# A change to a kernel

A Trainium2 kernel in raw Bass. Each change is traced through the code before it is run; then its result is given, and at the end why.

## The inputs

The reference program's inputs, by name, type and shape:

~~~text
x: float32 [12500, 128]
src: int32 [200000]
dst: int32 [200000]
edge_attr_9: float32 [200000, 9]
edge_weight: float32 [200000]
L0_gnn_Wq1: float32 [128, 128]
L0_gnn_bq1: float32 [128]
L0_gnn_Wk1: float32 [128, 128]
L0_gnn_bk1: float32 [128]
L0_gnn_Wv1: float32 [128, 128]
L0_gnn_bv1: float32 [128]
L0_gnn_We1: float32 [1, 128]
L0_gnn_Ws1: float32 [128, 128]
L0_gnn_bs1: float32 [128]
L0_gnn_Wq2: float32 [128, 128]
L0_gnn_bq2: float32 [128]
L0_gnn_Wk2: float32 [128, 128]
L0_gnn_bk2: float32 [128]
L0_gnn_Wv2: float32 [128, 128]
L0_gnn_bv2: float32 [128]
L0_gnn_We2: float32 [1, 128]
L0_gnn_Ws2: float32 [128, 128]
L0_gnn_bs2: float32 [128]
L1_gnn_w0: float32 [32, 1, 32]
L1_gnn_w1: float32 [32, 1, 32]
L1_gnn_w2: float32 [32, 1, 32]
L1_gnn_w3: float32 [32, 1, 32]
L1_gnn_w4: float32 [32, 1, 32]
~~~

## The kernel

This version passes the check below. Parts that the changes do not touch are left out, as marked.

~~~python
from contextlib import ExitStack
from math import factorial
import numpy as np
import concourse.bass as bass
from concourse import mybir
ALU = mybir.AluOpType
ACT = mybir.ActivationFunctionType
AX = mybir.AxisListType
F32 = mybir.dt.float32
BF16 = mybir.dt.bfloat16
I32 = mybir.dt.int32
P = 128
D = 128
H = 4
# ... lines 15 to 21 stand in the diff
MW = 352
NCOEF = 13
BIG = 1e38
KEY = 1e33
EPS = 1e-5
SCALE = float(1.0 / np.sqrt(np.float32(CH)))
CLAMPED = "the block numbers are clamped to 0 .. blocks - 1 where they are made"
def ceil_div(a, b):
    return (a + b - 1) // b
def sizes(n_nodes, n_edges):
    nb = ceil_div(n_nodes, P)
    nt = ceil_div(n_edges, C * P)
    groups = ceil_div(nt + nb - 1, NCH)
    groups += groups % 2
    return nb + nb % 2, nt, groups, ceil_div(groups * NCH, P)
def blocks_per_batch(nbe):
    return max(k for k in range(1, 8) if nbe % (2 * k) == 0 and nbe // k >= 6)
def wigner_112():
    def ratio(a, b):
        return float(a) / float(b)
    def coeff(j1, m1, j2, m2, j3, m3):
        vmin = int(max(-j1 + j2 + m3, -j1 + m1, 0))
        vmax = int(min(j2 + j3 + m1, j3 - j1 + j2, j3 + m3))
        f = lambda n: factorial(round(n))
        c = ((2.0 * j3 + 1.0) * ratio(f(j3 + j1 - j2) * f(j3 - j1 + j2) * f(j1 + j2 - j3) * f(j3 + m3) * f(j3 - m3),
                                         f(j1 + j2 + j3 + 1) * f(j1 - m1) * f(j1 + m1) * f(j2 - m2) * f(j2 + m2))) ** 0.5
        s = 0
        for v in range(vmin, vmax + 1):
            s += (-1) ** (v + j2 + m2) * ratio(f(j2 + j3 + m1 - v) * f(j1 - m1 + v),
                                                  f(v) * f(j3 - j1 + j2 - v) * f(j3 + m3 - v) * f(v + j1 - j2 - m3))
        return float(c * s)
    def basis(l):
        q = np.zeros((2 * l + 1, 2 * l + 1), dtype=np.complex128)
        for m in range(-l, 0):
            q[l + m, l + abs(m)] = 1 / np.sqrt(2)
            q[l + m, l - abs(m)] = -1j / np.sqrt(2)
        q[l, l] = 1
        for m in range(1, l + 1):
            q[l + m, l + abs(m)] = (-1) ** m / np.sqrt(2)
            q[l + m, l - abs(m)] = 1j * (-1) ** m / np.sqrt(2)
# ... lines 62 to 69 left out
def build(nc, x_p, src_t, dst_t, dlast, ew_t, attr_t, weights, out):
    n_rows = x_p.shape[0]
    n_nodes = weights["n_nodes"]
    n_edges = weights["n_edges"]
    NBE, NT, G, NBLK = sizes(n_nodes, n_edges)
# ... lines 75 to 77 left out
        return nc.dram_tensor(name, shape, dt, kind="Internal").ap()
# ... lines 79 to 87 left out
    with ExitStack() as top:
        def sem(name):
            return top.enter_context(nc.semaphore(name))
# ... lines 91 to 94 left out
        step_tables(nc, sem, locals())
        att = attention_sems(sem)
        with ExitStack() as mid:
# ... lines 98 to 101 left out
            node_phase(nc, sem, env, 0)
            attention_pass(nc, env, 0)
            node_phase(nc, sem, env, 1)
            attention_pass(nc, env, 1)
            node_phase(nc, sem, env, 2)
        with ExitStack() as mid:
            mtab = mid.enter_context(nc.sbuf_tensor("mtab", [P, NBE * MW], F32))
            env = dict(locals())
            message_pass(nc, sem, env)
            final_phase(nc, sem, env)
def step_tables(nc, sem, env):
# ... lines 113 to 121 left out
    with ExitStack() as c:
# ... lines 123 to 155 left out
        consts = sem("pre_consts"); consts0 = sem("pre_consts0"); dl_in = sem("pre_last"); cd = sem("pre_calc")
        bt = sem("pre_bt"); br = sem("pre_br"); bout = sem("pre_bout")
        gat = [sem(f"pre_gather{q}") for q in range(2)]
        rf = sem("pre_rowsf"); tr = sem("pre_tr"); ev = sem("pre_ev")
        atc = sem("pre_attr"); coz = sem("pre_coef"); tw = sem("pre_two")
        st = [sem(f"pre_store{q}") for q in range(2)]
# ... lines 162 to 165 left out
        def _(pool):
# ... lines 167 to 174 left out
            for k in range(NBLK):
                if k >= 2:
                    pool.wait_ge(tr, C * (k - 1))
# ... lines 178 to 198 left out
        def _(pe):
# ... lines 200 to 204 left out
            for k in range(NBLK):
                q = k % 2
                pe.wait_ge(rf, 3 * (k + 1))
                for r in range(C):
# ... lines 209 to 220 left out
                    last.then_inc(tr, 1)
        @block.scalar
        def _(act):
            for n in range(NBLK * C):
                k, r = n // C, n % C
                act.wait_ge(tr, n + 1)
# ... lines 227 to 233 left out
        def _(dve):
# ... lines 235 to 263 left out
            for k in range(NBLK):
                q = k % 2
                dve.wait_ge(gat[q], 64 * (k // 2 + 1))
                if k:
                    dve.wait_ge(tr, C * k)
# ... lines 269 to 275 left out
                for r in range(C):
                    dve.wait_ge(tr, C * k + r + 1)
# ... lines 278 to 299 left out
def node_phase(nc, sem, env, kind):
# ... lines 301 to 303 left out
    W = env["weights"]
# ... lines 305 to 307 left out
    with ExitStack() as c:
        def sb(nm, shape, dt=F32):
            return c.enter_context(nc.sbuf_tensor(name + nm, shape, dt))
        we_o = sb("we_o", [P, D]) if kind else None
        if kind < 2:
            we_q = sb("we_q", [P, D])
            wqe = sb("wqe", [P, D + H])
            bqe = sb("bqe", [P, D + H])
            w3 = sb("w3", [P, 3 * D])
            b3 = sb("b3", [P, 3 * D])
            wt = sb("wt", [P, 2, D])
            hT = sb("hT", [P, 2, D])
            kvs = sb("kvs", [P, 2, KB, 3 * D])
            pT = c.enter_context(nc.psum_tensor(name + "pT", [P, 2, 512], F32))
            pq = c.enter_context(nc.psum_tensor(name + "pq", [P, 2, 512], F32))
            pk = c.enter_context(nc.psum_tensor(name + "pk", [P, 2, 512], F32))
        if kind != 1:
            xin = sb("xin", [P, 2, KB, D])
            stat = sb("stat", [P, 2, KB, 6])
            mv = sb("mv", [P, 2, KB, 2])
            sd = sb("sd", [P, 2, KB])
            rs = sb("rs", [P, 2, KB])
            nb = sb("nb", [P, 2, KB])
        if kind:
            sin = sb("sin", [P, 2, KB, D])
            den = sb("den", [P, KB, H])
            rec = sb("rec", [P, KB, H])
            pwr = sb("pwr", [P, KB, H])
            t1 = sb("t1", [P, KB, D])
            t2 = sb("t2", [P, KB, D])
            t3 = sb("t3", [P, KB, D])
# ... lines 339 to 349 stand in the diff
        k_aggr = min(max(1, (KB - 1) // 3), KB - 1)
        k_norm = min(k_aggr + 3, KB - 1)
        loads = {0: 1, 1: 1, 2: 2}[kind]
        block = c.enter_context(nc.Block())
        def rows(ap, m, q):
            return ap[bass.ds((2 * m + q) * (KB * P), KB * P), :].rearrange("(k p) n -> p k n", p=P)
        def done(m, q, k):
            return (2 * m + q) * KB + (k + 1)
        def following(m, q):
            return (m, 1) if q == 0 else (m + 1, 0)
        def whole(eng, batch):
            batch(0, 0, 0, False)
            batch(0, 1, 1, False)
            with eng.Fori(1, HB - 1) as m:
                batch(m, 0, 2, False)
                batch(m, 1, 2, False)
            batch(HB - 1, 0, 2, False)
            batch(HB - 1, 1, 2, True)
        @block.sync
        def _(sp):
            if kind < 2:
                l = kind + 1
                def row(ap):
                    return ap.rearrange("(a n) -> a n", a=1).partition_broadcast(P)
                sp.dma_start(wqe[:, 0:D], W[f"Wq{l}"]).then_inc(wl, 16)
                sp.dma_start(bqe[:, 0:D], row(W[f"bq{l}"])).then_inc(wl, 16)
                for i, k in enumerate("kvs"):
                    sp.dma_start(w3[:, i * D:(i + 1) * D], W[f"W{k}{l}"]).then_inc(wl, 16)
                    sp.dma_start(b3[:, i * D:(i + 1) * D], row(W[f"b{k}{l}"])).then_inc(wl, 16)
                sp.dma_start(we_q[:, :], W[f"We{l}"].partition_broadcast(P)).then_inc(wl, 16)
            if kind > 0:
                sp.dma_start(we_o[:, :], W[f"We{kind}"].partition_broadcast(P)).then_inc(wl, 16)
            def batch(m, q, n, last):
                if n == 2:
                    sp.wait_ge(hr, done(m - 1, q, KB - 1))
                    sp.nop(nofuse=True)
                if kind != 1:
                    sp.dma_start(xin[:, q, :, :], rows(env["x_p"], m, q)).then_inc(xl[q], 16)
                if kind > 0:
                    sp.dma_start(sin[:, q, :, :], rows(env["skip_d"][kind - 1], m, q)).then_inc(xl[q], 16)
            whole(sp, batch)
        @block.gpsimd
        def _(pool):
            def batch(m, q, n, last):
                if kind < 2:
                    pool.wait_ge(kd, done(m, q, KB - 1))
                    pool.nop(nofuse=True)
                    pool.dma_start(rows(env["kv_d"][kind], m, q), kvs[:, q, :, 0:2 * D]).then_inc(st[q], 16)
                    pool.dma_start(rows(env["skip_d"][kind], m, q), kvs[:, q, :, 2 * D:3 * D]).then_inc(st[q], 16)
                else:
                    pool.wait_ge(hr, done(m, q, KB - 1))
# ... lines 401 to 407 left out
        def _(pe):
            if kind == 2:
                return
            def turn(m, q, k, first):
                i = (q * KB + k) % 2
                pe.wait_ge(hr, done(m, q, k))
                if not first:
                    pe.wait_ge(hs, done(m, q, k - 2))
                pe.transpose(pT[:, i, 0:D], h[:, q, k, :], ident[:, :]).then_inc(tt, 1)
            def project(m, q, k, first):
                i = (q * KB + k) % 2
                pe.wait_ge(hs, done(m, q, k))
                if not first:
                    pe.wait_ge(qd, done(m, q, k - 2))
                pe.matmul(pk[:, i, 0:3 * D], hT[:, i, :], w3[:, :], start=True, stop=True)
                pe.matmul(pq[:, i, 0:D + H], hT[:, i, :], wqe[:, :], start=True, stop=True).then_inc(mm, 1)
            def batch(m, q, n, last):
                for k in range(KB):
                    if k + 1 < KB:
                        turn(m, q, k + 1, n == 0 and k == 0)
                    elif not last:
                        turn(*following(m, q), 0, n == 0 and KB == 1)
                    project(m, q, k, n * KB + k < 2)
            pe.wait_ge(wx, 4)
            turn(0, 0, 0, True)
            whole(pe, batch)
        def deviations(act, m, q):
            act.wait_ge(ch, (2 * m + q) * per + (N_ROWS + N_STAT))
            act.activation(sd[:, q, :], mv[:, q, :, 1], ACT.Sqrt, bias=eps[:, 0:1]).then_inc(sq, 1)
        def normalise(act, m, q, n):
            act.wait_ge(ch, (2 * m + q) * per + per)
            if kind == 0 and n == 2:
                act.wait_ge(tt, done(m - 1, q, KB - 1))
            if kind == 2 and n == 2:
                act.wait_ge(st[q], m * 32)
            for k in range(KB):
                s, b = rs[:, q, k:k + 1], nb[:, q, k:k + 1]
                if kind == 0:
                    act.activation(h[:, q, k, :], xin[:, q, k, :], ACT.Relu, scale=s, bias=b).then_inc(hr, 1)
                else:
                    act.activation(h[:, q, k, 0:MUL], x1[:, q, k, 0:MUL], ACT.Relu, scale=s, bias=b)
                    act.activation(h[:, q, k, MUL:D].rearrange("p (i u) -> p i u", i=3),
                                   x1[:, q, k, MUL:D].rearrange("p (u i) -> p i u", i=3), ACT.Relu,
# ... lines 451 to 457 stand in the diff
                    normalise(act, m, q, n)
                    return
                for k in range(KB):
                    if kind == 0 and k == k_norm and not last:
                        deviations(act, *following(m, q))
                    i = (q * KB + k) % 2
                    act.wait_ge(tt, done(m, q, k))
                    if n * KB + k >= 2:
                        act.wait_ge(mm, done(m, q, k - 2))
                    act.activation(hT[:, i, :], pT[:, i, 0:D], ACT.Copy).then_inc(hs, 1)
                if kind == 0 and not last:
                    normalise(act, *following(m, q), min(n + 1, 2))
            if kind == 0:
                deviations(act, 0, 0)
                normalise(act, 0, 0, 0)
# ... lines 473 to 479 stand in the diff
                dve.tensor_tensor(wt[:, 1, :], bqe[:, 0:D], we_q[:, :], ALU.mult).then_inc(wx, 1)
                dve.wait_ge(wx, 2)
                dve.tensor_reduce(wqe[:, D:D + H], wt[:, 0, :].rearrange("p (h c) -> p h c", h=H), AX.X, ALU.add).then_inc(wx, 1)
                dve.tensor_reduce(bqe[:, D:D + H], wt[:, 1, :].rearrange("p (h c) -> p h c", h=H), AX.X, ALU.add).then_inc(wx, 1)
                dve.wait_ge(wx, 4)
            def heads(ap):
                return ap.rearrange("p k (h c) -> p k h c", h=H)
            def steps(m, q, n):
                def after(k):
                    dve.wait_ge(ch, (2 * m + q) * per + k)
                def tab(col, w):
                    return otab[:, bass.ds((2 * m + q) * (KB * OW), KB * OW)].rearrange("p (k w) -> p k w", w=OW)[:, :, col:col + w]
                def denominators():
                    dve.wait_ge(xl[q], (m + 1) * (16 * loads))
                    if n:
                        after(0)
                    dve.tensor_scalar(den[:, :, :], tab(D, H), 1e-30, None, ALU.max).then_inc(ch, 1)
                def reciprocals():
                    after(1)
                    dve.reciprocal(rec[:, :, :], den[:, :, :]).then_inc(ch, 1)
                def weight_sums():
                    after(2)
                    dve.tensor_tensor(pwr[:, :, :], tab(D + H, H), rec[:, :, :], ALU.mult).then_inc(ch, 1)
                def v_part():
                    r4 = rec[:, :, :].unsqueeze(3).to_broadcast((P, KB, H, CH))
                    dve.tensor_tensor(heads(t1[:, :, :]), heads(tab(0, D)), r4, ALU.mult).then_inc(ch, 1)
                def e_part():
                    after(3)
# ... lines 508 to 510 left out
                def both():
                    after(5)
                    if kind == 1 and n:
                        dve.wait_ge(hr, (2 * m + q) * KB)
                    dve.tensor_tensor(t3[:, :, :], t1[:, :, :], t2[:, :, :], ALU.add).then_inc(ch, 1)
                def with_skip():
                    after(6)
                    if kind == 1:
                        if n == 2:
                            dve.wait_ge(tt, done(m - 1, q, KB - 1))
                        dve.tensor_tensor(h[:, q, :, :], t3[:, :, :], sin[:, q, :, :], ALU.add).then_inc(hr, KB)
# ... lines 522 to 528 left out
                def stats():
                    if kind == 0:
                        dve.wait_ge(xl[q], (m + 1) * (16 * loads))
# ... lines 532 to 543 left out
                def inverse():
                    dve.wait_ge(sq, 2 * m + (q + 1))
# ... lines 546 to 556 left out
            def evacuate(m, q, k, n):
                i = (q * KB + k) % 2
                dve.wait_ge(mm, done(m, q, k))
                if k == 0 and n == 2:
                    dve.wait_ge(st[q], m * 32)
                dve.tensor_tensor(kvs[:, q, k, :], pk[:, i, 0:3 * D], b3[:, :], ALU.add).then_inc(kd, 1)
                dve.tensor_tensor(qtab[:, bass.ds(((2 * m + q) * KB + k) * QW, D + H)], pq[:, i, 0:D + H], bqe[:, :],
                                  ALU.add).then_inc(qd, 1)
# ... lines 565 to 567 left out
                        step()
                    return
                ahead = [] if last else steps(*following(m, q), min(n + 1, 2))
                for k in range(KB):
                    for place, step in ahead:
                        if place == k:
                            step()
                    evacuate(m, q, k, n)
            if kind < 2:
                for _, step in steps(0, 0, 0):
                    step()
            whole(dve, batch)
            if kind < 2:
                dve.memset(otab[:, :], 0.0)
def attention_sems(sem):
    names = ("oh", "ohT", "ohTc", "qmm", "prod", "qwe", "red", "al1", "alpha", "d4", "aT", "dTs", "pen", "scan1",
             "rowsT", "rw", "rowv", "cr", "fe", "fac", "cols", "cin", "scan2", "mx", "mT", "da", "p", "pp", "pw",
             "ohf", "vp", "vals", "agg", "oadd", "facps", "facn", "resc", "init")
    s = {k: sem("a_" + k) for k in names}
    for k in ("idx", "dl", "bA", "w", "bB"):
        s["ld_" + k] = [sem(f"a_ld_{k}{q}") for q in range(2)]
    s["kv"] = [[sem(f"a_kv{q}_{c}") for c in range(NCH)] for q in range(2)]
    return s
def attention_pass(nc, env, L):
    G, SP = env["G"], env["SP"]
    ident, ident_b, iota_b = env["ident"], env["ident_b"], env["iota_b"]
    qtab, otab = env["qtab"], env["otab"]
    S = env["att"]
    kv_d = env["kv_d"][L]
# ... lines 597 to 603 stand in the diff
        def psum(nm, shape, dt=F32):
            return c.enter_context(nc.psum_tensor(name + nm, shape, dt))
        kv = sb("kv", [P, 2 * T, 2 * D])
        idx = sb("idx", [P, 2 * T], I32)
        dl = sb("dl", [P, 2, T])
        wq = sb("wq", [P, 2, T])
        bA = sb("bA", [1, 2 * NCH], I32)
        bB = sb("bB", [1, 2 * NCH], I32)
        oh = sb("oh", [P, 2 * T, P], BF16)
        ohT = sb("ohT", [P, 2, C, P])
        ohf = sb("ohf", [P, 2, C, P])
        vals = sb("vals", [P, 2, C, OW])
        prod = sb("prod", [P, C, D])
        alpha = sb("alpha", [P, 2, H, T])
        qw = sb("qw", [P, 2, H, T])
        tmp = sb("tmp", [P, H, T])
        d4 = sb("d4", [P, H, T])
        pp = sb("pp", [P, 2, T, 2 * H])
        dTs = sb("dTs", [R4, P])
        pen = sb("pen", [R4, P + 1])
        f1 = sb("f1", [R4, P])
        b1 = sb("b1", [R4, P])
        cin = sb("cin", [R4, 2])
        mx = sb("mx", [R4, P])
        rw = sb("rw", [1, 4, H, T])
        fx = sb("fx", [1, H, T + 1])
        lx = sb("lx", [1, H, T + 1])
        dlx = sb("dlx", [1, T + 1])
        pc = sb("pc", [1, T])
# ... lines 633 to 678 left out
        def summed(m, q, ch, g):
            if ch >= LAG:
                return (*prev(m, q), ch - LAG) if 1 <= g <= G else None
            return (*prev(m, q, 2), ch - LAG + NCH) if 2 <= g <= G + 1 else None
# ... lines 683 to 740 left out
                gathers(m, 1, False)
        @block.tensor
        def _(pe):
            def turn_onehot(m, q, ch):
                pe.wait_ge(S["oh"], done(m, q, NCH, ch + 1))
                for r in range(C):
                    last = pe.transpose(ohT_ps[:, r * P:(r + 1) * P], oh[:, q * T + ch * C + r, :], ident_b[:, :])
                last.then_inc(S["ohT"], 1)
            def q_rows(m, q, ch):
                if ch == 0:
                    pe.wait_ge(S["ld_bA"][q], nth(m, 16))
                    pe.nop(nofuse=True)
                col = nc.values_load(bA[0:1, q * NCH + ch:q * NCH + ch + 1], engines=(mybir.EngineType.PE,), min_val=0,
                                     max_val=(env["NBE"] - 1) * QW, skip_runtime_bounds_check_because=CLAMPED)
                pe.wait_ge(S["ohTc"], done(m, q, NCH, ch + 1))
                for r in range(C):
                    last = pe.matmul(q_ps[:, ch % 2, r * QW:r * QW + D + H], ohT[:, ch % 2, r, :],
                                     qtab[:, bass.ds(col, D + H)], start=True, stop=True)
                last.then_inc(S["qmm"], 1)
            def sums(m, q, ch):
                pe.wait_ge(S["vp"], done(m, q, NCH, ch + 1))
                pe.wait_ge(S["vals"], done(m, q, NCH, ch + 1))
                for r in range(C):
                    last = pe.matmul(agg[:, ch % 2, 0:OW], ohf[:, ch % 2, r, :], vals[:, ch % 2, r, :],
                                     start=(r == 0), stop=(r == C - 1))
                last.then_inc(S["agg"], 1)
            def turn(m, q, g):
                hm, hq = prev(m, q)
                chain = 1 <= g <= G
# ... lines 770 to 795 stand in the diff
                    if g < G and ahead(m, q, ch, 2, g):
                        turn_onehot(*ahead(m, q, ch, 2, g))
                    if summed(m, q, ch, g):
                        sums(*summed(m, q, ch, g))
            turn_onehot(0, 0, 0)
            pe.wait_ge(S["ohTc"], done(0, 0, NCH, 1))
            turn_onehot(0, 0, 1)
            q_rows(0, 0, 0)
            turns(pe, turn)
        @block.scalar
        def _(act):
            def copy_ohT(m, q, ch):
                act.wait_ge(S["ohT"], done(m, q, NCH, ch + 1))
                if not early(m, q, ch):
                    cm, cq = (m, q) if ch >= 2 else prev(m, q)
                    act.wait_ge(S["qmm"], done(cm, cq, NCH, (ch - 2) % NCH + 1))
                act.activation(ohT[:, ch % 2, :, :].rearrange("p r n -> p (r n)"), ohT_ps[:, 0:C * P],
                               ACT.Copy).then_inc(S["ohTc"], 1)
            def onehots_32(m, q, u):
                if not early(m, q, u):
                    cm, cq = (m, q) if u >= 2 else prev(m, q)
                    act.wait_ge(S["agg"], done(cm, cq, NCH, (u - 2) % NCH + 1))
                act.activation(ohf[:, u % 2, :, :], oh[:, q * T + u * C:q * T + (u + 1) * C, :],
                               ACT.Copy).then_inc(S["ohf"], 1)
            def weights_in(m, q, u):
                if u == 0:
                    act.wait_ge(S["pw"], done(m, q, 1, 1))
                act.activation(vals[:, u % 2, :, D:OW], pp[:, q, u * C:(u + 1) * C, :], ACT.Copy).then_inc(S["vp"], 1)
            def turn(m, q, g):
                hm, hq = prev(m, q)
                chain = 1 <= g <= G
                for ch in range(NCH):
                    if g < G:
                        if ch == 0 and g >= 2:
                            pm, pq = prev(m, q, 2)
                            act.wait_ge(S["alpha"], done(pm, pq, 1, 1))
                        act.wait_ge(S["prod"], done(m, q, NCH, ch + 1))
# ... lines 833 to 846 stand in the diff
                        act.activation(fe[0:1, :], dm[0:1, :], ACT.Exp, scale=SCALE).then_inc(S["fe"], 1)
                    if chain and ch == LAG:
                        weights_in(hm, hq, 0)
                    nxt = summed(m, q, ch + 1, g) if ch + 1 < NCH else \
                        summed(*((m, 1) if q == 0 else (m + 1, 0)), 0, g + 1)
                    if nxt:
                        onehots_32(*nxt)
                        if nxt[2]:
# ... lines 855 to 861 stand in the diff
                                       scale=SCALE).then_inc(S["pp"], 1)
            copy_ohT(0, 0, 0)
            copy_ohT(0, 0, 1)
            turns(act, turn)
        @block.vector
        def _(dve):
            def onehots(m, q, ch):
                if ch == 0:
                    dve.wait_ge(S["ld_dl"][q], nth(m, 16))
                if not (isinstance(m, int) and m == 0):
                    pm, pq = prev(m, q, 2)
                    dve.wait_ge(S["ohf"], done(pm, pq, NCH, ch + 1))
                for r in range(C):
                    s = ch * C + r
                    last = dve.tensor_scalar(oh[:, q * T + s, :], iota_b[:, :], dl[:, q, s:s + 1], None, ALU.is_equal)
                last.then_inc(S["oh"], 1)
            def products(m, q, ch):
                if not (isinstance(m, int) and m == 0 and q == 0 and ch == 0):
                    cm, cq = (m, q) if ch else prev(m, q)
                    dve.wait_ge(S["red"], done(cm, cq, NCH, (ch - 1) % NCH + 1))
                dve.wait_ge(S["kv"][q][ch], nth(m, 16 * C))
                dve.wait_ge(S["qmm"], done(m, q, NCH, ch + 1))
                s = q * T + ch * C
                dve.tensor_tensor(prod[:, :, :], kv[:, s:s + C, 0:D],
                                  q_ps[:, ch % 2, 0:C * QW].rearrange("p (r w) -> p r w", w=QW)[:, :, 0:D],
                                  ALU.mult).then_inc(S["prod"], 1)
            def reduces(m, q, ch):
                dve.wait_ge(S["prod"], done(m, q, NCH, ch + 1))
                dve.tensor_reduce(alpha[:, q, :, ch * C:(ch + 1) * C].rearrange("p h r -> p r h"),
# ... lines 891 to 922 left out
            def row_keys(m, q):
                dve.wait_ge(S["dTs"], done(m, q, 1, 1))
                dve.tensor_tensor(pen[:, 1:P], dTs[:, 0:P - 1], dTs[:, 1:P], ALU.subtract).then_inc(S["pen"], 1)
            def row_scans(m, q):
# ... lines 927 to 967 left out
            def full_scans(m, q):
                dve.wait_ge(S["cin"], done(m, q, 1, 1))
                dve.tensor_tensor_scan(f1[:, :], pen[:, 0:P], aT_ps, cin[:, 0:1], ALU.add, ALU.max).then_inc(S["scan2"], 1)
                dve.tensor_tensor_scan(b1[:, ::-1], pen[:, P:0:-1], aT_ps[:, ::-1], cin[:, 1:2], ALU.add,
                                       ALU.max).then_inc(S["scan2"], 1)
            def maxima(m, q):
                dve.wait_ge(S["scan2"], done(m, q, 2, 2))
                dve.tensor_tensor(mx[:, :], f1[:, :], b1[:, :], ALU.max).then_inc(S["mx"], 1)
                dve.wait_ge(S["fe"], done(m, q, 1, 1))
                dve.tensor_scalar(fac[0:1, :], fe[0:1, :], -1.0, None, ALU.add).then_inc(S["fac"], 1)
            def below_max(m, q):
                dve.wait_ge(S["mT"], done(m, q, 1, 1))
                dve.tensor_tensor(tmp[:, :, :].rearrange("p h t -> p (h t)"), alpha[:, q, :, :].rearrange("p h t -> p (h t)"),
                                  mT_ps, ALU.subtract).then_inc(S["da"], 1)
            def times_weight(m, q):
                dve.wait_ge(S["ld_bB"][q], nth(m, 16))
                dve.wait_ge(S["pp"], done(m, q, 1, 1))
                wb = wq[:, q, :].unsqueeze(2).to_broadcast((P, T, H))
                dve.tensor_tensor(pp[:, q, :, H:2 * H], pp[:, q, :, 0:H], wb, ALU.mult).then_inc(S["pw"], 1)
            def factor(m, q):
                dve.wait_ge(S["facps"], done(m, q, 1, 1))
                dve.tensor_scalar(facn[:, :], fac_ps, 1.0, None, ALU.add).then_inc(S["facn"], 1)
            def rescale(m, q, col):
                dve.wait_ge(S["facn"], done(m, q, 1, 1))
                if before(m, q, 0):
                    pm, pq, _ = before(m, q, 0)
                    dve.wait_ge(S["oadd"], done(pm, pq, NCH, NCH))
                ov = otab[:, bass.ds(col, D)].rearrange("p (h c) -> p h c", h=H)
# ... lines 996 to 1004 stand in the diff
                    if 1 <= g <= G:
                        for piece in places.get((ch, place), ()):
                            if isinstance(piece, int):
                                carries(hm, hq, piece)
                            else:
                                piece(hm, hq)
                for ch in range(NCH):
                    now = summed(m, q, ch, g)
                    was = before(*now) if now else None
                    if g < G:
                        products(m, q, ch)
                    chain(ch, 1)
                    if was:
                        col = block_column(*was)
                    if now and now[2] == 0:
                        col0 = block_column(*now)
                    if g < G and ahead(m, q, ch, 2, g):
                        onehots(*ahead(m, q, ch, 2, g))
                    chain(ch, 2)
                    if now:
                        weighted(*now)
                    chain(ch, 3)
                    if g < G:
                        reduces(m, q, ch)
                    chain(ch, 4)
                    if was:
                        add_sums(*was, col)
                    chain(ch, 5)
# ... lines 1033 to 1049 left out
def message_pass(nc, sem, env):
    G, NBE = env["G"], env["NBE"]
    iota_b = env["iota_b"]
    mtab = env["mtab"]
    with ExitStack() as c:
# ... lines 1055 to 1070 left out
        ld = [sem(f"m_ld{q}") for q in range(2)]
        li = [sem(f"m_li{q}") for q in range(2)]
        hs = env["att"]["kv"]
        earlier = 2 * (G // 2) * 16 * C
        cs = sem("m_coef"); sq = sem("m_apart"); a0 = sem("m_a0"); a1 = sem("m_a1"); pr = sem("m_prod")
        p01 = sem("m_first_two"); rd = sem("m_vec"); ag = sem("m_agg_s"); ad = sem("m_add"); z = sem("m_zero")
# ... lines 1077 to 1110 left out
        def _(pool):
            def group(m, q, n):
                for ch in range(NCH):
                    if n == 2:
                        pm, pq = prev(m, q, 2)
                        pool.wait_ge(rd, done(pm, pq, NCH, ch + 1))
                        pool.wait_ge(a0, done(pm, pq, NCH, ch + 1))
                    if ch == 0:
                        pool.wait_ge(li[q], m * 16 + 16)
                    pool.nop(nofuse=True)
                    for r in range(C):
                        s = q * T + ch * C + r
                        pool.indirect_dma_start(
                            out=hv[:, s, :], out_offset=None, in_=env["h_d"],
                            in_offset=bass.IndirectOffsetOnAxis(ap=idx[:, s:s + 1], axis=0)).then_inc(hs[q][ch], 16)
            whole(pool, group)
        @block.scalar
        def _(act):
            act.wait_ge(z, 1)
            def group(m, q, n):
                act.wait_ge(ld[q], m * 48 + 48)
                if n == 2:
                    pm, pq = prev(m, q, 2)
                    act.wait_ge(rd, done(pm, pq, NCH, NCH))
                act.activation(co_ps[:, q, 0:T * NCOEF], co[:, q, :, :].rearrange("p t k -> p (t k)"),
                               ACT.Copy).then_inc(cs, 1)
                for ch in range(NCH):
                    if n or ch >= 2:
                        act.wait_ge(ag, done(*back(m, q, ch)[:2], NCH, back(m, q, ch)[2]))
                    for r in range(C):
# ... lines 1141 to 1147 stand in the diff
                    act.wait_ge(sq, done(m, q, NCH, ch + 1))
                    act.activation(oh[:, ch % 2, :, :], apart[:, ch % 2, :, :], ACT.Relu, scale=-1.0, bias=one[:, 0:1]).then_inc(a0, 1)
            whole(act, group)
        @block.tensor
        def _(pe):
            pe.wait_ge(z, 1)
            def group(m, q, n):
                for ch in range(NCH):
                    pe.wait_ge(a0, done(m, q, NCH, ch + 1))
                    pe.wait_ge(rd, done(m, q, NCH, ch + 1))
                    if n or ch >= 2:
                        bm, bq, bc = back(m, q, ch)
                        pe.wait_ge(ad, done(bm, bq, NCH, bc))
                    for r in range(C):
                        last = pe.matmul(agg[:, ch % 2, 0:MW], oh[:, ch % 2, r, :], vals[:, ch % 2, r, :],
                                         start=(r == 0), stop=(r == C - 1))
                    last.then_inc(ag, 1)
            whole(pe, group)
        @block.vector
        def _(dve):
            dve.memset(one[:, :], 1.0)
            dve.memset(mtab[:, :], 0.0).then_inc(z, 1)
            dve.wait_ge(z, 1)
            def block_column(m, q, ch):
                return nc.values_load(bB[0:1, q * NCH + ch:q * NCH + ch + 1], engines=(mybir.EngineType.DVE,), min_val=0,
                                      max_val=(NBE - 1) * MW, skip_runtime_bounds_check_because=CLAMPED)
            def add_sums(m, q, ch, col):
                dve.wait_ge(ag, done(m, q, NCH, ch + 1))
                if not (isinstance(m, int) and m == 0 and q == 0 and ch == 0):
                    dve.wait_ge(ad, done(m, q, NCH, ch))
                mb = mtab[:, bass.ds(col, MW)]
                dve.tensor_tensor(mb, agg[:, ch % 2, 0:MW], mb, ALU.add).then_inc(ad, 1)
            def group(m, q, n):
                dve.wait_ge(ld[q], m * 48 + 48)
                dve.wait_ge(cs, done(m, q, 1, 1))
                for ch in range(NCH):
# ... lines 1184 to 1190 stand in the diff
                        dve.wait_ge(rd, done(m, q, NCH, ch))
                    for i in range(3):
                        p = prod0[:, :, :, :] if i == 0 else \
                            prod12[:, i - 1, 0:C * D].rearrange("p (r k u) -> p r k u", r=C, k=4)
                        dve.tensor_tensor(p, hv[:, here, MUL + i * MUL:MUL + (i + 1) * MUL].unsqueeze(2)
                                          .to_broadcast((P, C, 4, MUL)),
                                          cp[:, q, s0:s0 + C, i:12:3].unsqueeze(3).to_broadcast((P, C, 4, MUL)),
                                          ALU.mult).then_inc(pr, 1)
                    dve.tensor_tensor(vals[:, ch % 2, :, D:D + 96].rearrange("p r (k u) -> p r k u", k=3),
                                      hv[:, here, 0:MUL].unsqueeze(2).to_broadcast((P, C, 3, MUL)),
                                      cp[:, q, s0:s0 + C, 9:12].unsqueeze(3).to_broadcast((P, C, 3, MUL)),
                                      ALU.mult).then_inc(a1, 1)
                    before = (bm, bq, bc - 1) if n or ch >= 2 else None
                    if before:
                        col = block_column(*before)
                    out = vals[:, ch % 2, :, D + 96:MW]
                    flat = lambda i: prod12[:, i, 0:C * D].rearrange("p (r w) -> p r w", r=C)
                    dve.wait_ge(pr, done(m, q, 3 * NCH, 3 * ch + 3))
                    dve.tensor_tensor(out, prod0[:, :, :, :].rearrange("p r k u -> p r (k u)"), flat(0), ALU.add).then_inc(p01, 1)
                    if before:
                        add_sums(*before, col)
                    dve.wait_ge(p01, done(m, q, NCH, ch + 1))
                    dve.tensor_tensor(out, out, flat(1), ALU.add).then_inc(rd, 1)
            whole(dve, group)
            for ch in (NCH - 2, NCH - 1):
                col = block_column(G // 2 - 1, 1, ch)
                add_sums(G // 2 - 1, 1, ch, col)
def final_phase(nc, sem, env):
    NBE = env["NBE"]
    ident, mtab = env["ident"], env["mtab"]
    W = env["weights"]
    KB = blocks_per_batch(NBE)
    HB = NBE // KB // 2
    r10 = 1.0 / float(np.sqrt(10.0))
    n0 = float(np.sqrt(1.0 / 64)) * r10
    n1 = float(np.sqrt(3.0 / 96)) * r10
    r3 = 1.0 / float(np.sqrt(3.0))
# ... lines 1228 to 1230 left out
    with ExitStack() as c:
# ... lines 1232 to 1241 left out
        wl = sem("f_wl"); wz = sem("f_wz"); wb = sem("f_wb"); xl = [sem(f"f_x{q}") for q in range(2)]
        rn = sem("f_rows"); tt = sem("f_tr"); mc = sem("f_mT"); mm = sem("f_mm"); ys = sem("f_y"); st = [sem(f"f_st{q}") for q in range(2)]
# ... lines 1244 to 1263 left out
        def _(sp):
            for r, k, _, _ in rows:
                sp.dma_start(wraw[r % P:r % P + MUL, r // P, :], W[f"w{k}"]).then_inc(wl, 16)
            def batch(m, q, n):
# ... lines 1268 to 1270 left out
                sp.dma_start(x1[:, q, :, :], dram_rows(env["x1_d"], m, q)).then_inc(xl[q], 16)
# ... lines 1272 to 1282 left out
        def _(pe):
            def turn(m, q, k, first):
# ... lines 1285 to 1290 left out
                last.then_inc(tt, 1)
            def batch(m, q, n):
                for k in range(KB):
# ... lines 1294 to 1302 left out
                    last.then_inc(mm, 1)
# ... lines 1304 to 1307 left out
        def _(act):
            def batch(m, q, n):
                for k in range(KB):
                    i = (q * KB + k) % 2
                    act.wait_ge(tt, done(m, q, k))
                    if n * KB + k >= 2:
                        act.wait_ge(mm, done(m, q, k - 2))
# ... lines 1315 to 1318 left out
        def _(dve):
            dve.memset(wbig[:, :, :], 0.0).then_inc(wz, 1)
            dve.wait_ge(wz, 1)
            dve.wait_ge(wl, 16 * len(rows))
# ... lines 1323 to 1325 left out
            def fetch(m, q, k, first):
                if not first:
                    dve.wait_ge(tt, done(m, q, k - 2))
                dve.tensor_copy(rows_now[:, (q * KB + k) % 2, :],
                                mtab[:, bass.ds(((2 * m + q) * KB + k) * MW, MW)]).then_inc(rn, 1)
            def batch(m, q, n):
                for k in range(KB):
# ... lines 1333 to 1335 left out
                    dve.wait_ge(mm, done(m, q, k))
                    if k == 0:
                        dve.wait_ge(xl[q], m * 16 + 16)
# ... lines 1339 to 1344 left out
def kernel(**inputs):
# ... lines 1346 to 1378 left out
    aps = {n: nc.dram_tensor(n, a.shape, _mybir.dt.from_np(a.dtype), kind="ExternalInput").ap() for n, a in arrays.items()}
    out = nc.dram_tensor("out", (NBE * P, D), F32, kind="ExternalOutput").ap()
    weights = {short: aps["in_" + short] for short in wnames}
    weights["n_nodes"], weights["n_edges"] = n_nodes, n_edges
    build(nc, aps["x_p"], aps["src_t"], aps["dst_t"], aps["dlast"], aps["ew_t"], aps["attr_t"], weights, out)
    r = _run(nc, [arrays], core_ids=[0])
    return r.results[0]["out"][:n_nodes]
~~~

## The check

Each version is built for the chip and then run in the instruction-level simulator with its race detector on. The run must end, and the outputs must be finite and agree with the reference within bounds. A version can fail by a data race, a semaphore race, a deadlock, NaN or inf, wrong values, a read of memory that it has not written, or a refusal by the build. The simulator fills memory that was never written with NaN and refuses most reads of bytes that still belong to an earlier tile.

## Change 1, to the kernel above

~~~diff
--- before.py
+++ after.py
@@ -15,7 +15,7 @@
 CH = D // H
 MUL = 32
 T = 24
-C = 3
+C = 2
 NCH = T // C
 QW = 136
 OW = 136
@@ -339,11 +339,14 @@
         h = sb("h", [P, 2, KB, D])
         x1 = sb("x1", [P, 2, KB, D]) if kind == 2 else None
         eps = sb("eps", [P, 1])
-        wl = sem(name + "weights"); wx = sem(name + "wx"); xl = [sem(name + f"x{q}") for q in range(2)]
-        ch = sem(name + "dve"); sq = sem(name + "sqrt"); hr = sem(name + "h"); tt = sem(name + "tr")
-        hs = sem(name + "hT"); mm = sem(name + "proj"); kd = sem(name + "kvs"); qd = sem(name + "q")
+        wl = sem(name + "weights"); xl = [sem(name + f"x{q}") for q in range(2)]
+        ch = sem(name + "dve"); hr = sem(name + "h")
         st = [sem(name + f"st{q}") for q in range(2)]
-        ez = sem(name + "eps")
+        if kind != 1:
+            sq = sem(name + "sqrt"); ez = sem(name + "eps")
+        if kind < 2:
+            wx = sem(name + "wx"); tt = sem(name + "tr"); hs = sem(name + "hT"); mm = sem(name + "proj")
+            kd = sem(name + "kvs"); qd = sem(name + "q")
         N_ROWS = {0: 0, 1: 6, 2: 8}[kind]
         N_STAT = 2 if kind != 1 else 0
         per = N_ROWS + (N_STAT + 2 if kind != 1 else 0)
@@ -451,7 +454,8 @@
                                    scale=s, bias=b).then_inc(hr, 1)
         @block.scalar
         def _(act):
-            act.wait_ge(ez, 1)
+            if kind != 1:
+                act.wait_ge(ez, 1)
             def batch(m, q, n, last):
                 if kind == 2:
                     deviations(act, m, q)
@@ -473,7 +477,8 @@
             whole(act, batch)
         @block.vector
         def _(dve):
-            dve.memset(eps[:, :], EPS).then_inc(ez, 1)
+            if kind != 1:
+                dve.memset(eps[:, :], EPS).then_inc(ez, 1)
             dve.wait_ge(wl, 16 * {0: 9, 1: 10, 2: 1}[kind])
             if kind < 2:
                 dve.tensor_tensor(wt[:, 0, :], wqe[:, 0:D], we_q[:, :], ALU.mult).then_inc(wx, 1)
@@ -597,7 +602,7 @@
     name = f"e{L}_"
     R4 = H * T
     NR = 9
-    LAG = 5
+    TURN, ROWS, COLS, BACK, LAG = 0, 2, 5, 6, 7
     with ExitStack() as c:
         def sb(nm, shape, dt=F32):
             return c.enter_context(nc.sbuf_tensor(name + nm, shape, dt))
@@ -770,26 +775,26 @@
                 for ch in range(NCH):
                     if g < G and ahead(m, q, ch, 1, g):
                         q_rows(*ahead(m, q, ch, 1, g))
-                    if chain and ch == 0:
+                    if chain and ch == TURN:
                         pe.wait_ge(S["alpha"], done(hm, hq, 1, 1))
                         pe.wait_ge(S["d4"], done(hm, hq, 1, 1))
                         pe.transpose(aT_ps, alpha[:, hq, :, :].rearrange("p h t -> p (h t)"), ident[:, :])
                         pe.transpose(dT_ps, d4[:, :, :].rearrange("p h t -> p (h t)"), ident[:, :]).then_inc(S["aT"], 1)
-                    if chain and ch == 1:
+                    if chain and ch == ROWS:
                         pe.wait_ge(S["scan1"], done(hm, hq, 2, 2))
                         for j, col in enumerate((f1[:, P - 1:P], b1[:, 0:1], dTs[:, 0:1], dTs[:, P - 1:P])):
                             last = pe.transpose(row_ps[0:1, j * R4:(j + 1) * R4], col, ident[0:R4, 0:R4])
                         last.then_inc(S["rowsT"], 1)
-                    if chain and ch == 3:
+                    if chain and ch == COLS:
                         pe.wait_ge(S["cr"], done(hm, hq, 2, 2))
                         for j in range(2):
                             last = pe.matmul(col_ps[:, j:j + 1], cr[0:1, j, :, :].rearrange("p h t -> p (h t)"), one[0:1, 0:1],
                                              start=True, stop=True)
                         last.then_inc(S["cols"], 1)
-                    if chain and ch == 4:
+                    if chain and ch == BACK:
                         pe.wait_ge(S["mx"], done(hm, hq, 1, 1))
                         pe.transpose(mT_ps, mx[:, :], ident[0:R4, 0:R4]).then_inc(S["mT"], 1)
-                    if chain and ch == 5:
+                    if chain and ch == LAG:
                         pe.wait_ge(S["ohf"], done(hm, hq, NCH, 1))
                         pe.wait_ge(S["fac"], done(hm, hq, 1, 1))
                         pe.matmul(fac_ps, ohf[0:1, 0, 0, :], fac[0:1, :], start=True, stop=True).then_inc(S["facps"], 1)
@@ -833,14 +838,14 @@
                         act.activation(qw[:, q, :, ch * C:(ch + 1) * C].rearrange("p h r -> p r h"),
                                        q_ps[:, ch % 2, 0:C * QW].rearrange("p (r w) -> p r w", w=QW)[:, :, D:D + H],
                                        ACT.Copy).then_inc(S["qwe"], 1)
-                    if chain and ch == 0:
+                    if chain and ch == TURN:
                         act.wait_ge(S["aT"], done(hm, hq, 1, 1))
                         act.activation(dTs[:, :], dT_ps, ACT.Copy, scale=KEY).then_inc(S["dTs"], 1)
-                    if chain and ch == 1:
+                    if chain and ch == ROWS:
                         act.wait_ge(S["rowsT"], done(hm, hq, 1, 1))
                         act.activation(rw[0:1, :, :, :].rearrange("p k h t -> p (k h t)"), row_ps[0:1, 0:4 * R4],
                                        ACT.Copy).then_inc(S["rw"], 1)
-                    if chain and ch == 3:
+                    if chain and ch == COLS:
                         act.wait_ge(S["cols"], done(hm, hq, 1, 1))
                         act.activation(cin[:, :], col_ps, ACT.Copy).then_inc(S["cin"], 1)
                         act.wait_ge(S["rowv"], done(hm, hq, NR, 8))
@@ -855,7 +860,7 @@
                             weights_in(*nxt)
                     if g < G and ahead(m, q, ch, 2, g):
                         copy_ohT(*ahead(m, q, ch, 2, g))
-                    if chain and ch == 4:
+                    if chain and ch == BACK:
                         act.wait_ge(S["da"], done(hm, hq, 1, 1))
                         act.activation(p2, tmp[:, :, :], ACT.Exp, scale=SCALE).then_inc(S["p"], 1)
                         act.activation(pp[:, hq, :, 0:H].rearrange("p t h -> p h t"), tmp[:, :, :], ACT.Exp,
@@ -996,9 +1001,10 @@
                 op = otab[:, bass.ds(col + D, 2 * H)].rearrange("p (k h) -> p k h", h=H)
                 dve.tensor_tensor(ov, ov, facn[:, :].unsqueeze(2).to_broadcast((P, H, CH)), ALU.mult).then_inc(S["resc"], 1)
                 dve.tensor_tensor(op, op, facn[:, :].unsqueeze(1).to_broadcast((P, 2, H)), ALU.mult).then_inc(S["resc"], 1)
-            places = {(0, 4): (row_keys,), (0, 5): (row_scans,), (1, 4): (1,), (1, 5): (2,), (2, 1): (3,), (2, 2): (4,),
-                      (2, 3): (5, 6), (2, 4): (7,), (2, 5): (8,), (3, 1): (9,), (3, 4): (full_scans,), (3, 5): (maxima,),
-                      (4, 4): (below_max,), (5, 1): (times_weight,), (5, 4): (factor,)}
+            places = {(TURN + 1, 1): (row_keys,), (TURN + 1, 3): (row_scans,), (ROWS + 1, 1): (1,), (ROWS + 1, 3): (2,),
+                      (ROWS + 1, 5): (3,), (ROWS + 2, 1): (4,), (ROWS + 2, 3): (5, 6), (ROWS + 2, 4): (7,), (ROWS + 2, 5): (8,),
+                      (COLS, 1): (9,), (COLS, 5): (full_scans,), (BACK, 1): (maxima,), (BACK, 4): (below_max,),
+                      (LAG, 1): (times_weight,), (LAG, 4): (factor,)}
             def turn(m, q, g):
                 hm, hq = prev(m, q)
                 def chain(ch, place):
@@ -1141,7 +1147,7 @@
                         s = ch * C + r
                         last = act.activation(apart[:, ch % 2, r, :], iota_b[:, :], ACT.Square, scale=-1.0, bias=dl[:, q, s:s + 1])
                     last.then_inc(sq, 1)
-                    act.wait_ge(hs[q][ch], m * 48 + (48 + earlier))
+                    act.wait_ge(hs[q][ch], m * (16 * C) + (16 * C + earlier))
                     for r in range(C):
                         s = ch * C + r
                         act.activation(vals[:, ch % 2, r, 0:D], hv[:, q * T + s, :], ACT.Copy, scale=co[:, q, s, 12:13])
@@ -1184,7 +1190,7 @@
                     if n or ch >= 2:
                         bm, bq, bc = back(m, q, ch)
                         dve.wait_ge(ag, done(bm, bq, NCH, bc))
-                    dve.wait_ge(hs[q][ch], m * 48 + (48 + earlier))
+                    dve.wait_ge(hs[q][ch], m * (16 * C) + (16 * C + earlier))
                     s0 = ch * C
                     here = slice(q * T + s0, q * T + s0 + C)
                     if n or ch:
~~~

### Trace

1. Hunks in diff order.
 - `C = 3` becomes 2, so `NCH` goes from 8 to 12. This touches all per-chunk shapes, counts and tables.
 - Node-phase semaphores: `sq`, `ez` exist only for kind != 1; `wx`, `tt`, `hs`, `mm`, `kd`, `qd` only for kind < 2. The `ez` wait and the `eps` memset become conditional.
 - `LAG` goes from 5 to 7, with names `TURN, ROWS, COLS, BACK = 0, 2, 5, 6`. The PE, ACT and DVE chain pieces move.
 - The message pass waits on `hs` with `16 * C` in place of 48.

2. Semaphore budget. `s["kv"]` holds 2 * NCH semaphores: 16 become 24, so +8. Kind 1 loses `sq` and `ez` (2); kind 2 loses six names. The total change is 0 against the 256 of the Trainium skill's overview page. The rise is exactly paid for.

3. Does any executed line use a name no longer bound? For kind 1, `deviations` uses `sq`, `eps`; its callers are `if kind == 2` and `if kind == 0` branches. `inverse` waits on `sq`; whether kind 1 lists it is in left-out lines, but `per` gives kind 1 six steps and no statistics. For kind 2, PE returns at once, the pool takes the `else` branch, ACT's batch returns before `tt`, `mm`, `hs`, and `normalise` tests `kind == 0` before `tt`. `with_skip` uses `tt` under `kind == 1`. `wx` stands under `kind < 2`. In kind 1 nothing printed reads `eps`. No unbound name is reached.

4. Shapes under C = 2. The products view takes 2 * 136 = 272 fp32 of a `q_ps` bank (408 before). `prod12` uses 256 columns. `row_ps` uses 4 * R4 = 384, unchanged because T stays 24. `bA`, `bB` become 24 entries, and indices `q * NCH + ch` reach 23. Chunk slots use `ch % 2`, and NCH = 12 is even, so parity continues across groups. Chunk 11 ends at column 24 = T. The other C-sized buffers shrink.

5. Literals that might hide the old C. `m * 48 + 48` on `hs` is replaced: each chunk has C gathers of 16, hence 32 per trip, and `earlier = 2 * (G // 2) * 16 * C` is already general. For m = 0 the wait is earlier + 32, which the two gathers supply; for m = 1, earlier + 64. Both users (ACT and DVE) are changed. `ld[q]` at 48 is a separate semaphore, whose loads are left out; `vals`, `a0` and `rd` waits use NCH. `pr` at `3 * NCH` counts `for i in range(3)`, not C.

6. Step tables: `gat[q]` waits for `64 * (k // 2 + 1)` and PE for `3 * (k + 1)` on `rf`. Are these C + 1 gathers and C conversions? The pool's gather lines are left out. Neighbouring waits already use `C * k` explicitly, and four per-edge tables (src, dst, ew, attr) would give 64 irrespective of C. The lines do not settle it; it remains a residual risk.

7. Lag arithmetic. `summed` at ch 7..11 gives u 0..4 of the previous group; in the next turn ch 0..6 gives u 5..11 of the group two back. All twelve are covered once, in order. `before(*now)` at ch 7 is u = 11 of the older group, so its addition falls in ch 7.

8. Chain start. PE at ch 0 waits for `alpha`, `d4` and writes `aT_ps`, `dT_ps`; ACT at ch 0 writes `dTs`. DVE `row_keys` now runs at (1,1), `row_scans` at (1,3). PE at ch 2 waits for `scan1`. DVE reaches (1,3) after `products(1)`, which needs `qmm(1)` from PE ch 0. No cycle. ACT at ch 2 then copies `rw`, and carry 1 runs at (3,1) after `products(3)`, whose `qmm(3)` PE issues at ch 2 before its scan wait. Closed.

9. Carries. The new order is 1 (3,1), 2 (3,3), 3 (3,5), 4 (4,1), 5 and 6 (4,3), 7 (4,4), 8 (4,5), 9 (5,1). All nine appear once, in order, and dictionary keys do not repeat. PE at ch 5 waits for `cr`: even if carry 9 supplies it, DVE reaches (5,1) with `qmm(5)` from PE ch 4. ACT at ch 5 waits for `cols` and `rowv` 8, then writes `cin` and `fe`. `full_scans` at (5,5) waits for `cin`. Before it stands `add_sums` of the sums PE issued in ch 4. No loop.

10. `maxima` moves to (6,1), after `products(6)`, needing `qmm(6)` from PE ch 5, issued ahead of the `cr` wait. PE at ch 6 first does `q_rows(7)`, needing `ohTc(7)`: ACT copies it at ch 5 after `turn_onehot(7)` of PE ch 5. Then PE waits for `mx`, which DVE gives at (6,1). `below_max` at (6,4) waits for `mT`. ACT at ch 6 waits for `da` only after its `onehots_32` and `copy_ohT(8)`. `onehots_32` for u = 0 needs `agg` of u = 10, issued at PE ch 5. Closed without a cycle.

11. LAG. `times_weight` at (7,1) waits for `pp` from ACT ch 6; ACT `weights_in` at ch 7 waits for `pw`, after a `prod(7)` wait that DVE satisfies first. PE's factor matmul reads `ohf[0:1, 0, 0, :]`; its `ohf` wait is met by u = 0 at ACT ch 6, in slot 0. Could u = 2 overwrite it? That copy waits for `agg` of u = 0, whose matmul follows the factor matmul on PE; the Trainium skill's TensorE page says matmuls complete in program order. `factor` at (7,4) precedes the ch 7 `add_sums`.

12. Reuse of `p2`, the riskiest overlap. If `weighted` reads it, the last reader of the old group is u = 11 at ch 6, between chain 2 and chain 3. ACT overwrites it at BACK = 6 only after `da`, raised by `below_max` at (6,4), later on the strict-FIFO DVE queue. The requirement is BACK = LAG - 1 with `weighted` before place 4, and it holds. `pp` has two slots.

13. Other reuse. DVE `onehots` for chunk c + 2 at turn ch c waits for `ohf` c + 2 of two groups back. ACT makes u = ch + 6 at each ch of the turn, so u = c + 2 is already converted at ch c - 4 or in the earlier turn. At ch 10 of the earlier turn, u = 0 was converted at ch 6. `kv` chunk c is free for gathers after `weighted` at ch c - 5 or earlier, while products need it at ch c. No deadlock.

14. PSUM banks. The layout of `aT_ps`, `mT_ps`, `fac_ps`, `col_ps` is left out. `full_scans` runs after `cin`, and the next PE chain write waits for `mx`. `below_max` against the factor matmul has no direct wait; the moved schedule creates no new pair there. The bank assignment cannot be closed further.

15. Last turns. At g = G the chain still runs without products, and at g = G + 1 only u 5..11 remain; `summed` returns None from ch 7 on, and at ch 11 of g = G + 1. The omitted tail adds the rest.

16. Weighing: no printed line yields a fault. The riskiest access is the `p2` overwrite at ch 6, closed by `act.wait_ge(S["da"], ...)`. The residual risks are the hidden gather counts of step 6 (a hang if tied to C) and the unseen bank layout. The forecast is a pass.

Verdict before the run: it passes the check (chance of passing: 83 in 100).

### Result

The version passed the check.

## Why change 1 passed

A near version deadlocked:

~~~text
DeadlockException: Deadlock detected!
simulate(): machine quiescent with 23 timeline(s) still parked — deadlock:
  core 0 I-13585: parked on SemWait { wait: SyncWait { sync_type: semaphore, id: 233, ant_name: Some("m_a1"), wait_mode: sem_ge_reg, wait_value: None, wait_reg: Some("SP_tmp_13582") }, receive_overhead_ns: 0 }
  core 0 I-13836: parked on SemWait { wait: SyncWait { sync_type: semaphore, id: 236, ant_name: Some("m_vec"), wait_mode: sem_ge_reg, wait_value: None, wait_reg: Some("Pool_tmp_13833") }, receive_overhead_ns: 8 }
[cut]
~~~

From that version to this one:

~~~diff
--- before.py
+++ after.py
@@ -1148,5 +1148,5 @@
                         last = act.activation(apart[:, ch % 2, r, :], iota_b[:, :], ACT.Square, scale=-1.0, bias=dl[:, q, s:s + 1])
                     last.then_inc(sq, 1)
-                    act.wait_ge(hs[q][ch], m * 48 + (48 + earlier))
+                    act.wait_ge(hs[q][ch], m * (16 * C) + (16 * C + earlier))
                     for r in range(C):
                         s = ch * C + r
@@ -1191,5 +1191,5 @@
                         bm, bq, bc = back(m, q, ch)
                         dve.wait_ge(ag, done(bm, bq, NCH, bc))
-                    dve.wait_ge(hs[q][ch], m * 48 + (48 + earlier))
+                    dve.wait_ge(hs[q][ch], m * (16 * C) + (16 * C + earlier))
                     s0 = ch * C
                     here = slice(q * T + s0, q * T + s0 + C)
~~~

The place easiest to break is the message pass, which waits on gather semaphores whose count per chunk follows `C`. In the printed code Pool issues `for r in range(C)` gathers per chunk, each `.then_inc(hs[q][ch], 16)`. One trip therefore adds 32 with `C = 2`, where it added 48 with `C = 3`. The start, `earlier = 2 * (G // 2) * 16 * C`, already followed `C`. The wait `m * (16 * C) + (16 * C + earlier)` asks for `earlier` + 32 at m = 0 and `earlier` + 64 at m = 1, just what has been issued.

The near version kept `m * 48 + (48 + earlier)` on ACT and DVE. At m = 0 both need `earlier` + 48 and `earlier` + 32 arrives. The next gathers on that semaphore belong to m = 1, and for them Pool first waits on `rd`, which DVE raises only after its own `hs` wait. That is a closed cycle on every schedule.

The message fits: a wait on `m_vec` (`rd`) with register `Pool_tmp_13833` is parked, and one on `m_a1` with `SP_tmp_13582`. DVE raises `a1` after its `hs` wait too, so both are downstream. The `hs` waits themselves are likely among the entries cut. In the kernel before the change 48 was right because `16 * C` was 48.

On a chip. No chip run of this version is shown, and a pass in the simulator leaves that open.

The trace in hindsight. Step 5 decided it: it recounted two gathers of 16 per chunk and found both users changed. Step 13 is false in "ACT makes u = ch + 6 at each ch of the turn": that holds for ch 0 to 5. At ch 6 to 11 the code gives (ch + 6) mod 12, so u = 0 to 4 of the previous group at ch 6 to 10 and u = 5 at ch 11. Its conclusion stands. Steps 6, 12 and 14 rested on left-out lines: the `gat` and `rf` counts, the placement of `p2`, the bank layout. The pass settles the counts of step 6, and for the simulator the overlap of step 12. The bank layout of step 14 stays unseen.

To carry over. When a change alters how many DMAs feed one semaphore per trip, recompute every wait on it, both the step per trip and the starting offset, on each engine that waits. A literal that equalled 16 times the old count can turn into a wait that is never met where the count falls, and into one that is met too early where it rises.
